# A change to a kernel

A Trainium2 kernel in raw Bass. Each change is traced through the code before it is run; then its result is given, and at the end why.

## The inputs

From the reference program:

~~~python
kernel_name = 'mk_gnn_resnorm_d1_gnn_r8_827ac8'
_drawn_inputs = setup_inputs
def setup_inputs(seed: int=0):
    np.random.seed(seed)
    _w = jnp.asarray
    def _rec_inputs():
        import jax
        import jax.numpy as jnp
        _gk = jax.random.key(seed)
        x = -0.000202 + 1 * jax.random.normal(jax.random.fold_in(_gk, 1), (12500, 64), jnp.float32)
        src = jax.random.randint(jax.random.fold_in(_gk, 2), (200000,), 0, 12500, jnp.int32)
        dst = jnp.minimum((12500 * jax.random.uniform(jax.random.fold_in(_gk, 3), (200000,)) ** 2.0).astype(jnp.int32), 99999)
        _o = jnp.argsort(dst, stable=True)
        src = src[_o]
        dst = dst[_o]
        edge_attr_41 = -0.000138925 + 0.999911 * jax.random.normal(jax.random.fold_in(_gk, 12), (200000, 41), jnp.float32)
        return (x, src, dst, edge_attr_41)
    x, src, dst, edge_attr_41 = _rec_inputs()
    def _L0_gnn_setup():
        import jax, jax.numpy as jnp
        import numpy as np
        N_NODES = 12500
        N_EDGES = 150000
        NODE_F = 64
        EDGE_F = 41
        EPS = 1e-05
        def _bn(x, gamma, beta):
            m = x.mean(axis=0)
            v = x.var(axis=0)
            return gamma * (x - m) * jax.lax.rsqrt(v + EPS) + beta
        key = jax.random.key(seed)
        ks = jax.random.split(key, 12)
        cat = 2 * NODE_F + EDGE_F
        return {'node_feats': jax.random.normal(ks[0], (N_NODES, NODE_F), dtype=jnp.float32), 'edge_feats': jax.random.normal(ks[1], (N_EDGES, EDGE_F), dtype=jnp.float32), 'src': jax.random.randint(ks[2], (N_EDGES,), 0, N_NODES, dtype=jnp.int32), 'dst': jax.random.randint(ks[3], (N_EDGES,), 0, N_NODES, dtype=jnp.int32), 'W1': jax.random.normal(ks[4], (NODE_F, cat), dtype=jnp.float32) / np.sqrt(cat), 'b1': jnp.zeros((NODE_F,), dtype=jnp.float32), 'W2': jax.random.normal(ks[5], (NODE_F, cat), dtype=jnp.float32) / np.sqrt(cat), 'b2': jnp.zeros((NODE_F,), dtype=jnp.float32), 'g1': jnp.ones((NODE_F,), dtype=jnp.float32), 'bt1': jnp.zeros((NODE_F,), dtype=jnp.float32), 'g2': jnp.ones((NODE_F,), dtype=jnp.float32), 'bt2': jnp.zeros((NODE_F,), dtype=jnp.float32), 'g3': jnp.ones((NODE_F,), dtype=jnp.float32), 'bt3': jnp.zeros((NODE_F,), dtype=jnp.float32)}
    _L0_gnn_all = _L0_gnn_setup()
    _L0_gnn_in = {k: v for k, v in _L0_gnn_all.items() if k in ('W1', 'b1', 'W2', 'b2', 'g1', 'bt1', 'g2', 'bt2', 'g3', 'bt3')}
    del _L0_gnn_all
    return {'x': x, 'src': src, 'dst': dst, 'edge_attr_41': edge_attr_41, 'L0_gnn_W1': _L0_gnn_in['W1'], 'L0_gnn_b1': _L0_gnn_in['b1'], 'L0_gnn_W2': _L0_gnn_in['W2'], 'L0_gnn_b2': _L0_gnn_in['b2'], 'L0_gnn_g1': _L0_gnn_in['g1'], 'L0_gnn_bt1': _L0_gnn_in['bt1'], 'L0_gnn_g2': _L0_gnn_in['g2'], 'L0_gnn_bt2': _L0_gnn_in['bt2'], 'L0_gnn_g3': _L0_gnn_in['g3'], 'L0_gnn_bt3': _L0_gnn_in['bt3']}
def setup_inputs(seed=0):
    import zlib
    import numpy as np
    out = dict(_drawn_inputs(seed))
    spreads = {'L0_gnn_b1': (0.0, 2.0),
     'L0_gnn_b2': (0.0, 0.1),
     'L0_gnn_g1': (1.0, 0.6),
     'L0_gnn_bt1': (0.0, 0.8),
     'L0_gnn_g2': (1.0, 0.6),
     'L0_gnn_bt2': (0.0, 2.0),
     'L0_gnn_g3': (1.0, 0.2),
     'L0_gnn_bt3': (0.0, 0.1)}
    factors = {}
    for name, (base, spread) in spreads.items():
        noise = np.random.default_rng([zlib.crc32(name.encode()), seed]).standard_normal(out[name].shape)
        drawn = base * np.exp(spread * noise) if base else spread * noise
        out[name] = jnp.asarray(drawn.astype(out[name].dtype))
    for name, factor in factors.items():
        out[name] = (out[name] * factor).astype(out[name].dtype)
    return out
~~~

## The kernel

This version passes the check below. Parts that the changes do not touch are left out, as marked.

~~~python
import numpy as np
import concourse.bass as bass
from concourse import mybir
from contextlib import ExitStack
F32 = mybir.dt.float32
I32 = mybir.dt.int32
ALU = mybir.AluOpType
ACT = mybir.ActivationFunctionType
AX = mybir.AxisListType
N_NODES, N_EDGES, F, EDGE_F = 12500, 200000, 64, 41
EPS = 1e-5
P = 128
HALF = 512
TILES = HALF // P
GROUPS = N_EDGES // (2 * HALF)
CHUNK = 3
CHUNKS = GROUPS // CHUNK
T_HALF = (N_EDGES - GROUPS * 2 * HALF) // 2
T_P = 80
T_TILES = T_HALF // T_P
HALVES = 2 * GROUPS + 2
MAIN = GROUPS * 2 * HALF
NODE_TILES = -(-N_NODES // P)
N_PAD = NODE_TILES * P
WIN = 84
WINDOWS = -(-N_NODES // WIN)
# ... lines 27 to 32 stand in the diff
PLAIN_MAX = 40.0
class Halves:
    def __init__(self, half, tile):
        self.half, self.tile, self.tiles = half, tile, half // tile
FULL, RAGGED = Halves(HALF, P), Halves(T_HALF, T_P)
def after(eng, sem, count):
    if isinstance(count, int) and count <= 0:
        return
    eng.wait_ge(sem, count)
def rounds(eng, total, slots, body):
    for s in range(slots):
        body(s, s, 0)
    turns = total // slots
    with eng.Fori(1, turns) as i:
        for s in range(slots):
            body(i * slots + s, s, i)
    for s in range(total - turns * slots):
        body(turns * slots + s, s, turns)
class Item:
    def __init__(self, c, slot, turn):
        self.c, self.slot, self.turn = c, slot, turn
        ragged = isinstance(c, int) and c == CHUNKS
        self.size, self.groups = (RAGGED, 1) if ragged else (FULL, CHUNK)
    def cols(self, buf):
        return buf[:] if self.size is FULL else buf[:, 0, 0:self.size.half]
def pipeline(eng, slots, lag, body):
    def step(t, s, turn):
        def back(k):
            c = t - k
            if isinstance(c, int) and not 0 <= c <= CHUNKS:
                return None
            return Item(c, (s - k) % slots, turn + (s - k) // slots)
        body(back)
    turns = CHUNKS // slots
    for t in range(2 * slots):
        step(t, t % slots, t // slots)
    with eng.Fori(2, turns) as i:
        for s in range(slots):
# ... lines 71 to 77 stand in the diff
        def dram(name, shape, dt=F32):
            return nc.dram_tensor(name, shape, dt, kind="Internal").ap()
        q_table = dram("q_table", [N_PAD, F])
        p_table = dram("p_table", [N_PAD, F])
        dst_f = dram("dst_f", [1, N_EDGES])
        base_f = dram("base_f", [1, HALVES])
        base_i = dram("base_i", [1, HALVES], I32)
# ... lines 85 to 88 left out
        def keep(name, shape, dt=F32):
            return ctx.enter_context(nc.sbuf_tensor(name, shape, dt))
        def sem(name):
            return ctx.enter_context(nc.semaphore(name))
# ... lines 93 to 111 left out
        bumps = sem("bumps")
        agg = keep("agg", [P, N_PAD])
        C_SLOTS = 12
        chunks = ctx.enter_context(ExitStack())
        s_all = chunks.enter_context(nc.sbuf_tensor("s_all", [P, C_SLOTS, CHUNK, HALF], F32))
        s_in = [s_all[:, s] for s in range(C_SLOTS)]
        EARLY = 8
        early = [agg[:, n * CHUNK * HALF:(n + 1) * CHUNK * HALF].rearrange("p (k w) -> p k w", k=CHUNK) for n in range(EARLY)]
        stage = ExitStack()
# ... lines 121 to 132 stand in the diff
            d_in = [d_two[s // 2][s % 2 * F:s % 2 * F + 1] for s in range(S)]
            near_one = [sb(f"near_one{s}", [P, TILES, WIN]) for s in range(S)]
            base_all = sb("base_all", [P, HALVES])
            z_sb = [sb(f"z_sb{s}", [P, HALF]) for s in range(S)]
            hot = sb("hot", [WIN, 2, HALF])
            qw_in = sb("qw_in", [WIN, F])
            w_edge = sb("w_edge", [2 * E_ROWS, P])
            w_rows = sb("w_rows", [P, P])
# ... lines 141 to 165 left out
            z_ps = [stage.enter_context(nc.psum_tensor(f"z_ps{s}", [P, HALF], F32)) for s in range(2)]
            xg_ps = [stage.enter_context(nc.psum_tensor(f"xg_ps{s}", [P, HALF], F32)) for s in range(2)]
            d_ps = stage.enter_context(nc.psum_tensor("d_ps", [P, 2, HALF], F32))
            q_ps = [stage.enter_context(nc.psum_tensor(f"q_ps{s}", [P, 4, 2 * F], F32)) for s in range(2)]
            p_ps = [z_ps[s][:].rearrange("p (b w) -> p b w", b=4) for s in range(2)]
            pair = q_ps[0][:, 0, :]
            iota_ps = q_ps[1][:].rearrange("p b w -> p (b w)")[:, 0:WIN]
            tiles_in, tiles_cast, places_made, iota_set, near_made = (
                sem(n) for n in ("tiles_in", "tiles_cast", "places_made", "iota_set", "near_made"))
            near_stored = [sem(f"near_stored{s}") for s in range(S)]
            src_in, dst_in, w_in, w_in2 = sem("src_in"), sem("dst_in"), sem("w_in"), sem("w_in2")
            x_loaded = [sem(f"x_loaded{n}") for n in range(BLOCKS)]
            q_stored = sem("q_stored")
# ... lines 179 to 184 stand in the diff
            q_loaded = [sem(f"q_loaded{s}") for s in range(S)]
            gathered = [sem(f"gathered{s}") for s in range(S)]
            z_stored = [sem(f"z_stored{s}") for s in range(S)]
            idx_ready, turned, xg_ready, dst_spread, hot_ready = (
                sem(n) for n in ("idx_ready", "turned", "xg_ready", "dst_spread", "hot_ready"))
            z_ready, z_copied, z_counted = sem("z_ready"), sem("z_copied"), sem("z_counted")
            z_ahead = sem("z_ahead")
# ... lines 192 to 202 stand in the diff
                sp.dma_start(src_idx[:], src_t).then_inc(src_in, 16)
                sp.dma_start(dst_hi, dst_h).then_inc(dst_in, 16)
                sp.dma_start(dst_ri[:], dst_hr).then_inc(dst_in, 16)
                sp.dma_start(w_q[:], w_dst).then_inc(w_in, 16)
                sp.dma_start(w_rows[:], w_src).then_inc(w_in, 16)
                sp.dma_start(b1_all[:], b1.partition_broadcast(P)).then_inc(w_in, 16)
                for n in range(BLOCKS):
                    sp.dma_start(x_in[n], xt[n]).then_inc(x_loaded[n], 16)
                sp.dma_start(dst_ti, dst_t).then_inc(tiles_in, 16)
                sp.dma_start(dst_tri, dst_r).then_inc(tiles_in, 16)
                sp.dma_start(src_idx_r[:], src_r).then_inc(w_in2, 16)
                sp.dma_start(w_edge[:], w_edges).then_inc(w_in2, 16)
                for n, v in enumerate((g1, bt1, g2, bt2, g3, bt3)):
                    for h in range(2):
                        sp.dma_start(gb[h * F:(h + 1) * F, n:n + 1], v.rearrange("(f a) -> f a", a=1)).then_inc(w_in2, 16)
# ... lines 218 to 220 left out
                sp.dma_start(dst_f[:, MAIN:].rearrange("a (p w) -> (a p) w", p=2), dst_rrf[:, 0, :]).then_inc(bases_out, 16)
# ... lines 222 to 227 left out
                sp.dma_start(base_s[:], base_i).then_inc(bases_in, 16)
                sp.dma_start(reach_row[:], reach).then_inc(bases_in, 16)
                sp.dma_start(base_all[:], base_f.rearrange("a h -> (a h)").partition_broadcast(P)).then_inc(bases_in, 16)
                def fetch_ahead(n):
# ... lines 232 to 248 stand in the diff
                        sp.dma_start(e_in[s][:, 0:size.half], e_ragged).then_inc(loaded[s], 16)
                    sp.dma_start(d_in[s][:, :, 0:size.half],
                                 dst_f[:, bass.ds(g * 2 * HALF, 2 * size.half)].rearrange("a (h w) -> a h w", h=2)).then_inc(loaded[s], 16)
                    if not general:
                        for h in range(2):
                            base = sp.value_load(base_s[:, bass.ds(g * 2 + h, 1)], min_val=0, max_val=N_PAD - WIN)
                            sp.dma_start(q_in[s][:, h, :], q_table[bass.ds(base, WIN), :]).then_inc(q_loaded[s], 16)
                    else:
                        with sp.Fori(0, WINDOWS) as w:
# ... lines 258 to 268 stand in the diff
                    for g in range(GROUPS + 1 - S, GROUPS):
                        store_near(g, g % S)
                    for s in range(S):
                        sp.wait_ge(near_stored[s], 16 * (-(-(GROUPS - s) // S)))
                    sp.wait_ge(z_ahead, 16 * (EARLY + C_SLOTS))
                sp.wait_ge(q_stored, 16 * BLOCKS)
                sp.wait_ge(flag_set, 1)
                spread = sp.value_load(flag[:], min_val=0, max_val=1)
                with sp.If(spread < 1):
                    all_groups(False)
                with sp.Else():
                    all_groups(True)
# ... lines 281 to 291 stand in the diff
                                                  in_offset=bass.IndirectOffsetOnAxis(ap=idx[s][0:size.tile, j:j + 1], axis=0)
                                                  ).then_inc(gathered[s], 16)
                for t in (ident, fold):
                    gp.memset(t[:], 0.0).then_inc(masks, 1)
                gp.memset(ones[:], 1.0).then_inc(made, 1)
                gp.iota(iota_row[:], [[1, WIN]], base=0, channel_multiplier=0, allow_small_or_imprecise_dtypes=True).then_inc(made, 1)
                gp.iota(iota_p[:], [[0, 1]], base=0, channel_multiplier=1, allow_small_or_imprecise_dtypes=True).then_inc(made, 1)
                gp.iota(win_col[:], [[WIN, WINDOWS]], base=0, channel_multiplier=1, allow_small_or_imprecise_dtypes=True).then_inc(made, 1)
                for n, (t, off) in enumerate(((ident, 0), (fold, 0), (fold, -F), (fold, F))):
                    gp.wait_ge(masks, 2 + n)
# ... lines 302 to 315 stand in the diff
                for n in range(BLOCKS):
                    pe.wait_ge(x_loaded[n], 16)
                    for i, part in enumerate(PARTS_OF_BLOCK):
                        after(pe, q_biased, 2 * n + i - 1)
                        for b in range(part.start, part.stop):
                            mm = pe.matmul(q_ps[i][:, b - part.start, :], x_in[n][:, b, :], w_q[:], start=True, stop=True)
                        mm.then_inc(projected, 1)
                        after(pe, p_copied, 2 * n + i - 1)
                        for b in range(part.start, part.stop):
                            mm = pe.matmul(p_ps[i][:, b - part.start, :], x_in[n][:, b, :], w_rows[:], start=True, stop=True)
                        mm.then_inc(p_projected, 1)
                pe.wait_ge(p_copied, 2 * BLOCKS)
                pe.wait_ge(w_in2, 14 * 16)
                pe.wait_ge(made, 4)
                pe.wait_ge(masks, 6)
                def window(s, w, which):
# ... lines 332 to 338 stand in the diff
                    for h in range(2):
                        mm = pe.matmul(d_ps[0:WIN, h, 0:w], ones[s % 2 * F:s % 2 * F + 1, 0:WIN], d_in[s][:, h, 0:w], start=True, stop=True)
                    mm.then_inc(dst_spread, 1)
                    after(pe, z_copied, g - 1)
                    pe.matmul(z_ps[s % 2][:, 0:w], w_edge[:], e_in[s][:, 0:w], start=True, stop=False)
                    if not general:
                        pe.wait_ge(q_loaded[s], 32 * turn + 32)
                        pe.wait_ge(hot_ready, g + 1)
                        window(s, w, lambda h: q_in[s][:, h, :]).then_inc(hot_used, 1)
                    else:
                        pe.sem_inc(bumps, 1)
                        with pe.Fori(0, WINDOWS) as k:
# ... lines 351 to 357 stand in the diff
                    if isinstance(g, int) and g < S:
                        after(pe, xg_ready, g - 1)
                        for t in range(size.tiles):
                            mm = pe.transpose(xg_ps[s % 2][:, t * size.tile:(t + 1) * size.tile], edges(t), eye)
                        mm.then_inc(turned, 1)
# ... lines 363 to 374 stand in the diff
                with pe.If(spread < 1):
                    all_groups(False)
                with pe.Else():
                    pe.sem_inc(win_used, 1)
                    all_groups(True)
            @blk.scalar
            def _(act):
                q_view, p_view = (table.rearrange("(p n b) f -> n p (b f)", p=P, b=2 * PAIRS) for table in (q_table, p_table))
                for n in range(BLOCKS):
                    for i, part in enumerate(PARTS_OF_BLOCK):
                        act.wait_ge(p_projected, 2 * n + i + 1)
                        act.activation(p_out[n][:, part, :], p_ps[i][:, 0:part.stop - part.start, :], ACT.Copy).then_inc(p_copied, 1)
                    act.wait_ge(p_copied, 2 * n + 2)
                    act.dma_start(p_view[n], p_out[n].rearrange("p b f -> p (b f)")).then_inc(p_stored, 16)
# ... lines 389 to 394 left out
                def copy_z(g, s, turn, size):
                    act.wait_ge(z_ready, g + 1)
                    after(act, z_counted, g - S + 1)
                    after(act, z_stored[s], 16 * turn)
                    act.activation(z_sb[s][:, 0:size.half], z_ps[s % 2][:, 0:size.half], ACT.Copy).then_inc(z_copied, 1)
# ... lines 400 to 411 stand in the diff
                act.wait_ge(aggr, 3)
                act.activation(tmp[:, 7:8], tmp[:, 6:7], ACT.Sqrt).then_inc(rooted, 1)
                act.preload_act_table_set("sigmoid_and_others")
            @blk.vector
            def _(v):
                def indices(g, s):
                    v.tensor_copy(idx[s][:], src_idx[:, bass.ds(g, 1), :].rearrange("p a j -> p (a j)")).then_inc(idx_ready, 1)
# ... lines 419 to 429 left out
                for lo in (low, low_r):
                    v.tensor_scalar(lo[:, 0, :], lo[:, 0, :], float(N_PAD - WIN), None, ALU.min).then_inc(prep, 1)
# ... lines 432 to 436 left out
                v.sem_inc(lows, 1)
                for n in range(BLOCKS):
                    for i, part in enumerate(PARTS_OF_BLOCK):
                        pairs = part.stop - part.start
                        v.wait_ge(projected, 2 * n + i + 1)
                        v.tensor_tensor(q_out[n][:, part, :].rearrange("p b (h f) -> p (b h) f", f=F),
                                        q_ps[i][:, 0:pairs, :].rearrange("p b (h f) -> p (b h) f", f=F),
                                        b1_all[:].rearrange("p (a f) -> p a f", a=1).broadcast_to([P, 2 * pairs, F]), ALU.add).then_inc(q_biased, 1)
# ... lines 445 to 447 left out
                v.tensor_scalar(node_col[:], base_all[:], iota_p[:], None, ALU.add).then_inc(prep, 1)
# ... lines 449 to 457 left out
                v.tensor_tensor(rel[:].rearrange("p g (h t) -> p g h t", h=2), dst_tf[:].rearrange("p g (h t) -> p g h t", h=2),
                                base_all[:, 0:2 * GROUPS].rearrange("p (g h a) -> p g h a", h=2, a=1).broadcast_to([P, GROUPS, 2, TILES]),
                                ALU.subtract).then_inc(places_made, 1)
                v.tensor_tensor(rel_r[:].rearrange("p (h t) -> p h t", h=2), dst_rf[:].rearrange("p (h t) -> p h t", h=2),
                                base_all[0:T_P, 2 * GROUPS:].rearrange("p (h a) -> p h a", a=1).broadcast_to([T_P, 2, T_TILES]),
                                ALU.subtract).then_inc(places_made, 1)
                v.wait_ge(places_made, 2)
                v.wait_ge(iota_set, 1)
                def near_of(g, s, turn):
                    shape = [P, TILES, WIN]
                    after(v, near_stored[s], 16 * turn)
# ... lines 469 to 475 stand in the diff
                        for h in range(2):
                            hots = v.tensor_scalar(hot[:, h, 0:size.half], d_ps[0:WIN, h, 0:size.half],
                                                   node_col[0:WIN, bass.ds(g * 2 + h, 1)], None, ALU.is_equal)
                        hots.then_inc(hot_ready, 1)
                    else:
                        v.sem_inc(bumps, 1)
                        with v.Fori(0, WINDOWS) as k:
                            v.wait_ge(win_used, g * WINDOWS + k + 1)
                            for h in range(2):
                                hots = v.tensor_scalar(hot[:, h, 0:size.half], d_ps[0:WIN, h, 0:size.half],
                                                       win_col[0:WIN, bass.ds(k, 1)], None, ALU.is_equal)
# ... lines 487 to 505 stand in the diff
                    v.tensor_scalar(summary[:, 0:1], tmp[:, 10:11], 0.0, float(COUNTED * HALF), ALU.mult, ALU.add).then_inc(summed_up, 1)
                    v.tensor_copy(summary[:, 1:2], tmp[:, 10:11]).then_inc(summed_up, 1)
                    v.tensor_scalar(summary[:, 2:3], tmp[:, 11:12], float(COUNTED * HALF), None, ALU.mult).then_inc(summed_up, 1)
                    for g in range(COUNTED, GROUPS):
                        group(g, g % S, FULL, general, g + S < GROUPS)
                        near_of(g, g % S, g // S)
                        if g + S == GROUPS:
                            v.tensor_copy(idx[g % S][0:T_P, 0:2 * T_TILES], src_idx_r[:]).then_inc(idx_ready, 1)
# ... lines 514 to 526 left out
        with stage:
            def sb(name, shape, dt=F32):
                return stage.enter_context(nc.sbuf_tensor(name, shape, dt))
# ... lines 530 to 533 left out
            z_loaded = [sem(f"z_loaded{s}") for s in range(S)]
            r_loaded, gated, s_counted = sem("r_loaded"), sem("gated"), sem("s_counted")
            aggr, paired, rooted, bn2_steps = sem("aggr2"), sem("paired2"), sem("rooted2"), sem("bn2_steps")
# ... lines 537 to 539 left out
            ones_set, high_steps, high_set, highs = (sem(n) for n in ("ones_set", "high_steps", "high_set", "highs"))
# ... lines 541 to 551 left out
            def _(sp):
                def load(n, c, s, turn):
                    if isinstance(n, int) and n < S:
                        return
                    after(sp, s_counted, EARLY + last_in_slot(n, c) + 1)
                    sp.dma_start(s_in[s], chunk_of(c)).then_inc(z_loaded[s], 16)
# ... lines 558 to 560 left out
            def _(act):
# ... lines 562 to 573 left out
            def _(gp):
# ... lines 575 to 578 left out
            def _(v):
                for n in range(EARLY):
                    v.wait_ge(gated, n + 1)
                    for k in range(CHUNK):
                        ins = v.bn_stats(stats[:, (C_SLOTS + n) * CHUNK + k, :], early[n][:, k, :])
                    ins.then_inc(s_counted, 1)
                def count(n, c, s, turn):
                    v.wait_ge(gated, EARLY + n + 1)
                    for k in range(CHUNK):
                        ins = v.bn_stats(stats[:, bass.ds(c * CHUNK + k, 1), :].rearrange("p a k -> p (a k)"), s_in[s][:, k, :])
# ... lines 589 to 608 left out
            def _(pe):
# ... lines 610 to 614 left out
        with stage:
            def sb(name, shape, dt=F32):
                return stage.enter_context(nc.sbuf_tensor(name, shape, dt))
            H, BATCH = 6, 6
# ... lines 619 to 628 left out
            sum_ps = [stage.enter_context(nc.psum_tensor(f"sum_ps{s}", [P, 512], F32)) for s in range(CHUNK)]
# ... lines 630 to 650 left out
            def _(sp):
# ... lines 652 to 663 left out
            def _(act):
# ... lines 665 to 689 left out
            def _(gp):
# ... lines 691 to 697 left out
            def _(pe):
                def window_sums(m, k, hots):
                    n = m.size
                    for t in range(n.tiles):
                        for h in range(2):
                            mm = pe.matmul(sum_ps[k][h * F:(h + 1) * F, 0:WIN], h_rows[m.slot % 2][0:n.tile, k, t, h * F:(h + 1) * F],
                                           hots[0:n.tile, h * n.tiles + t, :], start=(t == 0), stop=(t == n.tiles - 1))
                    return mm
                def step(back, general):
                    if m := back(2):
                        pe.wait_ge(h_ready, m.c + 1)
                        for k in range(m.groups):
                            after(pe, rows_ready, m.c * CHUNK + k - 3)
                            for t in range(m.size.tiles):
                                mm = pe.transpose(turn_of(m, k)[0:m.size.tile, t, :], h_buf[m.slot % H][:, k, t * m.size.tile:(t + 1) * m.size.tile], ident[:])
# ... lines 713 to 733 left out
            def _(v):
# ... lines 735 to 745 left out
                def add(m, k, h, base):
# ... lines 747 to 765 left out
                def bases_of(m):
                    row = base_c[:, m.c, 0:2 * m.groups]
                    _, bases = nc.values_load_multi_w_load_instructions(
                        row, engines=[mybir.EngineType.DVE], min_val=0, max_val=N_PAD - WIN,
                        skip_runtime_bounds_check_because="the bases are clipped to this range where they are made")
                    return bases
                def all_plain():
# ... lines 773 to 775 left out
                    for t in range(CHUNKS + 4):
                        rows, sums, hots = item(t - 2), item(t - 3), item(t - 1)
# ... lines 778 to 791 left out
                def step_general(back):
# ... lines 793 to 797 left out
                    if m := back(3):
                        part = win_rel[0:m.size.tile, 0:2 * m.size.tiles]
# ... lines 800 to 825 left out
        with stage:
            def sb(name, shape, dt=F32):
                return stage.enter_context(nc.sbuf_tensor(name, shape, dt))
            S, V = 4, 3
# ... lines 830 to 846 left out
            y_ps = [stage.enter_context(nc.psum_tensor(f"y_ps{s}", [P, 512], F32)) for s in range(S)]
# ... lines 848 to 860 left out
            def _(sp):
# ... lines 862 to 867 left out
            def _(gp):
# ... lines 869 to 882 left out
                for n in range(N):
                    part = inv_dev[n % S][:, 0:width(n)]
# ... lines 885 to 891 left out
            def _(pe):
                for n in range(N):
                    after(pe, f_counted, n - S + 1)
                    after(pe, f_copied, n - S + 1)
                    for h in range(2):
                        mm = pe.matmul(y_ps[n % S][h * F:(h + 1) * F, 0:width(n)], fold[:, 0:F],
# ... lines 898 to 918 left out
            def _(act):
# ... lines 920 to 928 left out
                def invert(n):
                    part = inv_dev[n % S][:, 0:width(n)]
# ... lines 931 to 943 left out
            def _(v):
# ... lines 945 to 954 left out
                for n in range(N):
                    part = refine[n % V][:, 0:width(n)]
                    v.wait_ge(inv_squared, n + 1)
                    v.scalar_tensor_tensor(part, var_ps[n % V][:, 0:width(n)], eps[:], part, ALU.add, ALU.mult).then_inc(multiplied, 1)
                    v.scalar_tensor_tensor(y[:, PARTS[n]], y_ps[n % S][:, 0:width(n)], shift[:], inv_dev[n % S][:, 0:width(n)],
                                           ALU.add, ALU.mult).then_inc(divided, 1)
                    v.wait_ge(multiplied, n + 1)
                    v.tensor_scalar(part, part, -0.5, 1.5, ALU.mult, ALU.add).then_inc(refined, 1)
# ... lines 963 to 967 left out
def norm_coefficients(v, stats, counted, count, gamma, beta, coef, tmp, pair, aggr, paired, rooted, steps):
    n = [0]
    def step(ins):
        n[0] += 1
        ins.then_inc(steps, 1)
# ... lines 973 to 975 left out
    v.sem_inc(aggr, 1)
# ... lines 977 to 981 left out
    v.sem_inc(aggr, 1)
    v.wait_ge(paired, 2)
    step(v.tensor_scalar(tmp[:, 6:7], pair[:, 1:2], 0.5, EPS, ALU.mult, ALU.add))
    v.sem_inc(aggr, 1)
# ... lines 986 to 990 left out
def kernel(**inputs):
    import concourse.bacc as bacc
    from concourse.bass_utils import run_bass_kernel_spmd
    a = {k: np.asarray(v) for k, v in inputs.items()}
    x, src, dst, e = a["x"], a["src"], a["dst"], a["edge_attr_41"]
    w1 = a["L0_gnn_W1"]
    x_pad = np.zeros((N_PAD, F), x.dtype)
    x_pad[:N_NODES] = x
    xt = x_pad.reshape(P, BLOCKS, PAIRS, 2, F).transpose(1, 3, 4, 2, 0).reshape(BLOCKS, P, PAIRS, P)
    def by_half(v, width):
        return v.reshape(2, -1, width).transpose(0, 2, 1).reshape(2 * width, -1)
# ... lines 1002 to 1007 stand in the diff
    e_ragged = np.zeros((2, E_ROWS, T_HALF), e.dtype)
    e_ragged[:, :EDGE_F] = e[MAIN:].reshape(2, T_HALF, EDGE_F).transpose(0, 2, 1)
    w_src = np.zeros((2, F, 2, F), w1.dtype)
    w_dst = np.zeros((2, F, 2, F), w1.dtype)
    w_edges = np.zeros((2, E_ROWS, 2, F), w1.dtype)
    for h in range(2):
        w_edges[h, :EDGE_F, h] = w1[:, 2 * F:].T
# ... lines 1015 to 1021 stand in the diff
        "e_main": e_main.reshape(GROUPS, 2 * E_ROWS, HALF), "e_ragged": e_ragged.reshape(2 * E_ROWS, T_HALF),
        "x": x, "w_dst": w_dst.reshape(P, P), "w_src": w_src.reshape(P, P), "w_edges": w_edges.reshape(2 * E_ROWS, P), "b1": a["L0_gnn_b1"],
        "g1": a["L0_gnn_g1"], "bt1": a["L0_gnn_bt1"], "g2": a["L0_gnn_g2"], "bt2": a["L0_gnn_bt2"],
        "g3": a["L0_gnn_g3"], "bt3": a["L0_gnn_bt3"],
    }
    arrays = {k: np.ascontiguousarray(v) for k, v in arrays.items()}
    nc = bacc.Bacc("TRN2", target_bir_lowering=False, num_devices=1)
    args = [nc.dram_tensor(k, v.shape, mybir.dt.from_np(v.dtype), kind="ExternalInput").ap() for k, v in arrays.items()]
# ... lines 1030 to 1033 left out
~~~

## The check

Each version is built for the chip and then run in the instruction-level simulator with its race detector on. The run must end, and the outputs must be finite and agree with the reference within bounds. A version can fail by a data race, a semaphore race, a deadlock, NaN or inf, wrong values, a read of memory that it has not written, or a refusal by the build. The simulator fills memory that was never written with NaN and refuses most reads of bytes that still belong to an earlier tile. The race detector takes semaphore waits and drains, with what follows from them, as order. Queue order serves between TensorE's matmuls and transposes, except in the row-tile case below; on another engine it does not order a compute instruction's write after an earlier compute instruction's read, whatever the distance. It also counts as data races, when nothing orders them, two engines on one PSUM bank and 32-partition quadrant, reads included; two matmuls from different row tiles of one tiling mode into one bank and quadrant; and two Pool instructions in which different Q7 cores both read or both write the same 16 partitions, the cores being counted from each operand's start partition. A wait on an engine's compute instruction covers its earlier compute instructions. Most reads of SBUF or PSUM bytes last written under another tensor's name are refused, padding included.

## Change 1, to the kernel above

~~~diff
--- before.py
+++ after.py
@@ -27,6 +27,10 @@
 PAIRS = 7
 BLOCKS = NODE_TILES // (2 * PAIRS)
 PARTS_OF_BLOCK = [slice(0, 4), slice(4, PAIRS)]
+SLOTS = 4
+BY_HAND = P // (2 * SLOTS)
+HAND = range(3, 43)
+PIECES = 16
 E_ROWS = 48
 D_ROWS, D_HALVES = 78, 5
 EXP_CAP = 1e18
@@ -71,7 +75,7 @@
             step(i * slots + s, s, i)
     for t in range(turns * slots, CHUNKS + 1 + lag):
         step(t, t % slots, t // slots)
-def build(nc, xt, x_nodes, src_t, src_r, dst_t, dst_r, dst_h, dst_hr, e_main, e_ragged,
+def build(nc, xt, x_low, x_high, hand_src, x_nodes, src_t, src_r, dst_t, dst_r, dst_h, dst_hr, e_main, e_ragged,
           x, w_dst, w_src, w_edges, b1, g1, bt1, g2, bt2, g3, bt3, out):
     ctx = ExitStack()
     with ctx:
@@ -121,12 +125,16 @@
         with stage:
             def sb(name, shape, dt=F32):
                 return stage.enter_context(nc.sbuf_tensor(name, shape, dt))
-            S = 4
+            S = SLOTS
             src_idx = sb("src_idx", [P, GROUPS, 2 * TILES], I32)
             src_idx_r = sb("src_idx_r", [T_P, 2 * T_TILES], I32)
             idx = [sb(f"idx{s}", [P, 2 * TILES], I32) for s in range(S)]
             rows = [sb(f"rows{s}", [P, TILES, 2, F]) for s in range(S)]
             xg = [sb(f"xg{s}", [P, HALF]) for s in range(2)]
+            low_table = s_all[:].rearrange("p s k w -> p (s k w)")[:, 0:N_PAD]
+            high_table = agg
+            hand_idx = [sb(f"hand_idx{s}", [1, 4 * BY_HAND], I32) for s in range(S)]
+            xh = sb("xh", [P, P])
             e_in = [sb(f"e_in{s}", [2 * E_ROWS, HALF]) for s in range(S)]
             q_in = [sb(f"q_in{s}", [WIN, 2, F]) for s in range(S)]
             d_two = [sb(f"d_two{n}", [F + 1, 2, HALF]) for n in range(S // 2)]
@@ -179,6 +187,8 @@
             projected, q_biased = sem("projected"), sem("q_biased")
             p_projected, p_copied, p_stored = sem("p_projected"), sem("p_copied"), sem("p_stored")
             hot_used = sem("hot_used")
+            tables_in, by_dve, by_act = sem("tables_in"), sem("by_dve"), sem("by_act")
+            hand_loaded = [sem(f"hand_loaded{s}") for s in range(S)]
             dst_cast, lows, bases_out, bases_in, flag_set = (sem(n) for n in ("dst_cast", "lows", "bases_out", "bases_in", "flag_set"))
             made, masks, prep = sem("made"), sem("masks"), sem("prep")
             loaded = [sem(f"loaded{s}") for s in range(S)]
@@ -192,11 +202,39 @@
             win_loaded, win_hot, win_used = sem("win_loaded"), sem("win_hot"), sem("win_used")
             aggr, paired, rooted, bn1_steps = sem("aggr"), sem("paired"), sem("rooted"), sem("bn1_steps")
             R_SLOT, R_TURN = GROUPS % S, GROUPS // S
-            FETCH_AT = GROUPS // S * S - 32
+            FETCH_AT = HAND.stop * S
             COUNTED = GROUPS // S * S - S
             summary = stats[:, COUNTED - 1, 3:6]
             late_stats = stats[:].rearrange("p g k -> p (g k)")[:, COUNTED * 6 - 3:]
             summed_up = sem("summed_up")
+            class Turns:
+                def __init__(self, first, stop, by_hand, before):
+                    self.first, self.stop, self.by_hand, self.before = first, stop, by_hand, before
+                def tiles_by_dma(self, s, size=FULL):
+                    return size.tiles - (1 if self.by_hand and s == S - 1 else 0)
+                def gathered(self, s, turn, size=FULL):
+                    done = self.before[s] + (turn - self.first) * 2 * self.tiles_by_dma(s)
+                    return 16 * (done + 2 * self.tiles_by_dma(s, size))
+                def part(self, s, turn):
+                    return (turn - self.first) * S + s + 1
+            def following(first, stop, by_hand, turns=None):
+                before = [0] * S
+                if turns:
+                    before = [turns.before[s] + (turns.stop - turns.first) * 2 * turns.tiles_by_dma(s) for s in range(S)]
+                return Turns(first, stop, by_hand, before)
+            EARLIER = following(0, HAND.start, False)
+            WITH_HAND = following(HAND.start, HAND.stop, True, EARLIER)
+            LATER = following(HAND.stop, R_TURN, False, WITH_HAND)
+            HAND_DONE = (len(HAND) + 1) * S
+            def all_turns(eng, body, stop=R_TURN):
+                for s in range(S):
+                    body(s, s, 0, EARLIER)
+                for turns in (EARLIER, WITH_HAND, LATER):
+                    if turns.by_hand:
+                        eng.wait_ge(tables_in, 2 * PIECES * 16)
+                    with eng.Fori(max(turns.first, 1), min(turns.stop, stop)) as i:
+                        for s in range(S):
+                            body(i * S + s, s, i, turns)
             blk = stage.enter_context(nc.Block())
             @blk.sync
             def _(sp):
@@ -232,17 +270,36 @@
                     c = C_SLOTS + n
                     for s in range(S):
                         sp.wait_ge(z_stored[s], 16 * (-(-((c + 1) * CHUNK - s) // S)))
+                    sp.wait_ge(by_dve, HAND_DONE)
+                    sp.wait_ge(by_act, HAND_DONE)
                     sp.dma_start(early[n] if n < EARLY else s_in[n - EARLY], chunk_of(c)).then_inc(z_ahead, 16)
                 def store_near(g, s):
                     sp.wait_ge(near_made, g + 1)
                     sp.dma_start(near_mem[bass.ds(g, 1)].rearrange("a p w -> (a p) w"),
                                  near_one[s][:].rearrange("p t n -> p (t n)")).then_inc(near_stored[s], 16)
-                def load(g, s, size, general):
+                def load_tables(n):
+                    if n == 0:
+                        sp.wait_ge(p_stored, 16 * BLOCKS)
+                        sp.wait_ge(places_made, 2)
+                    w = N_PAD // PIECES
+                    for table, x_t in ((low_table, x_low), (high_table, x_high)):
+                        sp.dma_start(table[:, n * w:(n + 1) * w], x_t[:, n * w:(n + 1) * w]).then_inc(tables_in, 16)
+                def load_hand(s, turn):
+                    part = WITH_HAND.part(s, turn)
+                    sp.wait_ge(by_dve, part)
+                    sp.wait_ge(by_act, part)
+                    sp.dma_start(hand_idx[s][:], hand_src[bass.ds(turn, 1), s]).then_inc(hand_loaded[s], 16)
+                def load(g, s, size, general, hand_turn=None):
                     if isinstance(g, int) and FETCH_AT <= g < FETCH_AT + EARLY + C_SLOTS:
                         fetch_ahead(g - FETCH_AT)
+                    if isinstance(g, int) and S <= g < S + PIECES // 2:
+                        load_tables(2 * (g - S))
+                        load_tables(2 * (g - S) + 1)
                     after(sp, z_ready, g - S + 1)
                     if not isinstance(g, int) or g >= S:
                         store_near(g - S, s)
+                    if hand_turn is not None:
+                        load_hand(s, hand_turn)
                     if size is FULL:
                         sp.dma_start(e_in[s][:], e_main[bass.ds(g, 1)].rearrange("a r w -> (a r) w")).then_inc(loaded[s], 16)
                     else:
@@ -258,11 +315,11 @@
                             sp.wait_ge(win_used, g * WINDOWS + w + 1)
                             sp.dma_start(qw_in[:], q_table[bass.ds(w * WIN, WIN), :]).then_inc(win_loaded, 16)
                 def all_groups(general):
-                    for g in range(S):
-                        load(g, g, FULL, general)
-                    with sp.Fori(1, FETCH_AT // S) as i:
+                    for g in range(HAND.start * S):
+                        load(g, g % S, FULL, general)
+                    with sp.Fori(HAND.start, HAND.stop) as i:
                         for s in range(S):
-                            load(i * S + s, s, FULL, general)
+                            load(i * S + s, s, FULL, general, i)
                     for g in range(FETCH_AT, GROUPS):
                         load(g, g % S, FULL, general)
                     load(GROUPS, R_SLOT, RAGGED, general)
@@ -281,11 +338,11 @@
                 sp.nop()
             @blk.gpsimd
             def _(gp):
-                def gather(g, s, size, table):
+                def gather(g, s, size, table, tiles):
                     gp.wait_ge(idx_ready, g + 1)
                     after(gp, z_ready, g - S + 1)
                     gp.sem_inc(bumps, 1)
-                    for t in range(size.tiles):
+                    for t in range(tiles):
                         for h in range(2):
                             j = h * size.tiles + t
                             gp.indirect_dma_start(out=rows[s][0:size.tile, t, h, :], out_offset=None, in_=table,
@@ -302,14 +359,15 @@
                     gp.affine_select(out=t[:], in_=t[:], compare_op=ALU.not_equal, fill=1.0, base=off,
                                      pattern=[[-1, P]], channel_multiplier=1).then_inc(masks, 1)
                 for g in range(S):
-                    gather(g, g, FULL, x)
+                    gather(g, g, FULL, x, TILES)
                 gp.wait_ge(p_stored, 16 * BLOCKS)
-                with gp.Fori(1, R_TURN) as i:
-                    for s in range(S):
-                        gather(i * S + s, s, FULL, p_table)
+                for turns in (EARLIER, WITH_HAND, LATER):
+                    with gp.Fori(max(turns.first, 1), turns.stop) as i:
+                        for s in range(S):
+                            gather(i * S + s, s, FULL, p_table, turns.tiles_by_dma(s))
                 for g in range(R_TURN * S, GROUPS):
-                    gather(g, g % S, FULL, p_table)
-                gather(GROUPS, R_SLOT, RAGGED, p_table)
+                    gather(g, g % S, FULL, p_table, TILES)
+                gather(GROUPS, R_SLOT, RAGGED, p_table, T_TILES)
             @blk.tensor
             def _(pe):
                 pe.wait_ge(w_in, 48)
@@ -332,7 +390,7 @@
                     for h in range(2):
                         mm = pe.matmul(z_ps[s % 2][h * F:(h + 1) * F, 0:w], which(h), hot[:, h, 0:w], start=False, stop=False)
                     return mm
-                def group(g, s, turn, size, general):
+                def group(g, s, turn, turns, size, general):
                     w = size.half
                     pe.wait_ge(loaded[s], 32 * turn + 32)
                     after(pe, hot_ready, g)
@@ -351,7 +409,7 @@
                             pe.wait_ge(win_loaded, (g * WINDOWS + k + 1) * 16)
                             pe.wait_ge(win_hot, g * WINDOWS + k + 1)
                             window(s, w, lambda h: qw_in[:]).then_inc(win_used, 1)
-                    pe.wait_ge(gathered[s], turn * 2 * TILES * 16 + 2 * size.tiles * 16)
+                    pe.wait_ge(gathered[s], turns.gathered(s, turn, size))
                     def edges(t):
                         return rows[s][0:size.tile, t, :, :].rearrange("p h f -> p (h f)")
                     eye = ident[0:size.tile, 0:size.tile]
@@ -363,12 +421,19 @@
                         pe.wait_ge(xg_ready, g + 1)
                         mm = pe.matmul(z_ps[s % 2][:, 0:w], w_rows[:], xg[s % 2][:, 0:w], start=False, stop=True)
                     else:
-                        for t in range(size.tiles):
+                        by_dma = turns.tiles_by_dma(s, size)
+                        for t in range(by_dma):
                             mm = pe.matmul(z_ps[s % 2][:, t * size.tile:(t + 1) * size.tile], edges(t), eye, start=False, stop=(t == size.tiles - 1))
+                        if by_dma < size.tiles:
+                            pe.wait_ge(by_dve, turns.part(s, turn) + S)
+                            pe.wait_ge(by_act, turns.part(s, turn) + S)
+                            mm = pe.matmul(z_ps[s % 2][:, by_dma * P:], w_rows[:], xh[:], start=False, stop=True)
                     mm.then_inc(z_ready, 1)
                 def all_groups(general):
-                    rounds(pe, GROUPS, S, lambda g, s, turn: group(g, s, turn, FULL, general))
-                    group(GROUPS, R_SLOT, R_TURN, RAGGED, general)
+                    all_turns(pe, lambda g, s, turn, turns: group(g, s, turn, turns, FULL, general))
+                    for g in range(R_TURN * S, GROUPS):
+                        group(g, g % S, R_TURN, LATER, FULL, general)
+                    group(GROUPS, R_SLOT, R_TURN, LATER, RAGGED, general)
                     pair_sums(pe, fold, tmp, pair, aggr, paired)
                 pe.wait_ge(flag_set, 1)
                 spread = pe.value_load(flag[:], min_val=0, max_val=1)
@@ -400,12 +465,28 @@
                     act.wait_ge(z_copied, g + 1)
                     to = edge_mem[bass.ds(g, 1)].rearrange("a p w -> (a p) w") if size is FULL else edge_mem_r
                     act.dma_start(to, z_sb[s][:, 0:size.half]).then_inc(z_stored[s], 16)
-                def rows_and_z(g, s, turn, size):
+                def gather_by_hand(s, turn):
+                    act.wait_ge(hand_loaded[s], 16 * (turn - HAND.start + 1))
+                    act.sem_inc(bumps, 1)
+                    _, places = nc.values_load_multi_w_load_instructions(
+                        hand_idx[s][:, 2 * BY_HAND:], engines=[mybir.EngineType.Activation], min_val=0, max_val=N_NODES - 1,
+                        skip_runtime_bounds_check_because="src holds rows of x")
+                    for j in range(BY_HAND):
+                        col = (2 * s + 1) * BY_HAND + j
+                        ins = act.activation(xh[:, col:col + 1], low_table[:, bass.ds(places[2 * j], 1)], ACT.Identity,
+                                             bias=high_table[:, bass.ds(places[2 * j + 1], 1)])
+                    ins.then_inc(by_act, 1)
+                def rows_and_z(g, s, turn, turns, size):
                     if isinstance(g, int) and g < S:
                         copy_rows(g, s, size)
+                    if turns.by_hand:
+                        gather_by_hand(s, turn)
                     copy_z(g, s, turn, size)
-                rounds(act, GROUPS, S, lambda g, s, turn: rows_and_z(g, s, turn, FULL))
-                rows_and_z(GROUPS, R_SLOT, R_TURN, RAGGED)
+                act.sem_inc(by_act, S)
+                all_turns(act, lambda g, s, turn, turns: rows_and_z(g, s, turn, turns, FULL))
+                for g in range(R_TURN * S, GROUPS):
+                    rows_and_z(g, g % S, R_TURN, LATER, FULL)
+                rows_and_z(GROUPS, R_SLOT, R_TURN, LATER, RAGGED)
                 act.preload_act_table_set("sqrt_and_others")
                 for s in range(S):
                     act.wait_ge(z_stored[s], 16 * (GROUPS // S + (s <= R_SLOT)))
@@ -469,7 +550,18 @@
                     v.tensor_tensor(near_one[s][:], iota_ps.rearrange("p (a n) -> p a n", a=1).broadcast_to(shape),
                                     rel[:, bass.ds(g, 1), 0:TILES].rearrange("p a (t n) -> p (a t) n", n=1).broadcast_to(shape),
                                     ALU.is_equal).then_inc(near_made, 1)
-                def group(g, s, size, general, more):
+                def gather_by_hand(s, turn):
+                    v.wait_ge(hand_loaded[s], 16 * (turn - HAND.start + 1))
+                    v.sem_inc(bumps, 1)
+                    _, places = nc.values_load_multi_w_load_instructions(
+                        hand_idx[s][:, 0:2 * BY_HAND], engines=[mybir.EngineType.DVE], min_val=0, max_val=N_NODES - 1,
+                        skip_runtime_bounds_check_because="src holds rows of x")
+                    for j in range(BY_HAND):
+                        col = 2 * s * BY_HAND + j
+                        ins = v.tensor_tensor(xh[:, col:col + 1], low_table[:, bass.ds(places[2 * j], 1)],
+                                              high_table[:, bass.ds(places[2 * j + 1], 1)], ALU.add)
+                    ins.then_inc(by_dve, 1)
+                def group(g, s, size, general, more, hand_turn=None):
                     v.wait_ge(dst_spread, g + 1)
                     if not general:
                         after(v, hot_used, g)
@@ -487,19 +579,19 @@
                             hots.then_inc(win_hot, 1)
                         v.wait_ge(win_hot, g * WINDOWS + WINDOWS)
                         v.sem_inc(hot_ready, 1)
+                    if hand_turn is not None:
+                        gather_by_hand(s, hand_turn)
                     if more:
                         v.wait_ge(z_ready, g + 1)
                         indices(g + S, s)
                     v.wait_ge(z_copied, g + 1)
                     v.bn_stats(stats[:, bass.ds(g, 1), :].rearrange("p a k -> p (a k)"), z_sb[s][:, 0:size.half]).then_inc(z_counted, 1)
                 def all_groups(general):
-                    for g in range(S):
-                        group(g, g, FULL, general, True)
-                        near_of(g, g, 0)
-                    with v.Fori(1, GROUPS // S - 1) as i:
-                        for s in range(S):
-                            group(i * S + s, s, FULL, general, True)
-                            near_of(i * S + s, s, i)
+                    def full(g, s, turn, turns):
+                        group(g, s, FULL, general, True, turn if turns.by_hand else None)
+                        near_of(g, s, turn)
+                    v.sem_inc(by_dve, S)
+                    all_turns(v, full, GROUPS // S - 1)
                     v.wait_ge(z_counted, COUNTED)
                     v.bn_aggr(tmp[:, 10:12], stats[:, 0:COUNTED, :]).then_inc(summed_up, 1)
                     v.wait_ge(summed_up, 1)
@@ -1002,6 +1094,11 @@
     def by_tile(v):
         return v[:MAIN].reshape(GROUPS, 2, TILES, P).transpose(3, 0, 1, 2), v[MAIN:].reshape(2, T_TILES, T_P).transpose(2, 0, 1)
     src_t, src_r = by_tile(src)
+    by_hand = src[:MAIN].reshape(GROUPS, 2, TILES, P)[SLOTS - 1:GROUPS // SLOTS * SLOTS:SLOTS, :, TILES - 1]
+    hand_src = by_hand.transpose(0, 2, 1).reshape(-1, SLOTS, 4 * BY_HAND)
+    x_low, x_high = np.zeros((P, N_PAD), x.dtype), np.zeros((P, N_PAD), x.dtype)
+    x_low[:F, :N_NODES] = x.T
+    x_high[F:, :N_NODES] = x.T
     dst_t, dst_r = by_tile(dst)
     e_main = np.zeros((GROUPS, 2, E_ROWS, HALF), e.dtype)
     e_main[:, :, :EDGE_F] = e[:MAIN].reshape(GROUPS, 2, HALF, EDGE_F).transpose(0, 1, 3, 2)
@@ -1015,7 +1112,7 @@
         w_src[h, :, h] = w1[:, :F].T
         w_dst[h, :, h] = w1[:, F:2 * F].T
     arrays = {
-        "xt": xt, "x_nodes": by_half(x, F),
+        "xt": xt, "x_low": x_low, "x_high": x_high, "hand_src": hand_src, "x_nodes": by_half(x, F),
         "src_t": src_t.reshape(P, GROUPS, 2 * TILES), "src_r": src_r.reshape(T_P, 2 * T_TILES),
         "dst_t": dst_t.reshape(P, GROUPS, 2 * TILES), "dst_r": dst_r.reshape(T_P, 2 * T_TILES), "dst_h": dst[:MAIN].reshape(D_ROWS, D_HALVES, HALF),
         "dst_hr": dst[MAIN:].reshape(2, 1, T_HALF),
~~~

### Trace

1. The hunks, in the order of the diff.
 - Constants: `SLOTS` 4, `BY_HAND` 128/8 = 16, `HAND` 3..42, `PIECES` 16.
 - `build` takes `x_low`, `x_high`, `hand_src`.
 - SBUF: `low_table` is a view of `s_all`, `high_table` is `agg`. New are `hand_idx[4]` of [1,64] and `xh` of [128,128].
 - Semaphores: `tables_in`, `by_dve`, `by_act`, `hand_loaded[4]`.
 - `FETCH_AT` goes from 160 to 172; `Turns` and `all_turns` replace `rounds`.
 - SP: `fetch_ahead` waits for the hand work; `load_tables` and `load_hand` are added; the loop split moves.
 - Pool: slot 3 gathers three tiles in hand turns.
 - PE: new `gathered` counts and a matmul from `xh`.
 - ACT and DVE: `gather_by_hand`, each after an initial increment of 4.
 - Host: the three new arrays.

2. Sizes. GROUPS = 195, R_TURN = 48, R_SLOT = 3, T_HALF = 160, T_TILES = 2, N_PAD = 12544. `s_all` has 12·3·512 = 18432 columns, so a 12544-column view fits, and `agg` is exactly 12544 wide. Growth is 512 + 4·256 = 1536 B per partition. The allocations in lines 141 to 165 are left out, so no total can be formed.

3. Host layout. `[SLOTS - 1:GROUPS // SLOTS * SLOTS:SLOTS, :, TILES - 1]` takes groups 3, 7, ..., 191, tile 3: shape (48,2,128). After the transpose and reshape it is (48,4,64). Slot s holds edges 32s..32s+31 as pairs (half 0, half 1). DVE takes entries 0..31, so 16 edges into columns 32s+j. ACT takes 32..63 into 32s+16+j. Four slots fill all 128 columns, and row `turn` is group 4·turn+3. `hand_src[bass.ds(turn, 1), s]` is [1,64], matching `hand_idx[s]`. Types are int32 on both sides.

4. Are the values right? `x_low` has x.T on partitions 0..63 and zeros above; `x_high` is the reverse. Their sum at two columns is the transposed row pair. `w_rows.T @ xh` is the product that the first four groups form from `xg`, and that `p_table` holds for the others. The output columns 384..511 are tile 3. The opening `w_edge` matmul with `start=True` covers the whole bank, and the last writes tile 3 with `stop=True`. Values agree.

5. `gathered` counts. EARLIER: turn 2 gives 16·(16+8) = 384. WITH_HAND, slot 3: before 24, turn 3 gives 16·30 = 480, turn 42 gives 16·(24+234+6) = 4224. LATER, slot 3: before 264, turn 43 gives 16·272 = 4352. Ragged turn 48 gives 16·(264+40+4) = 4928. Pool issues 8 per turn, then 6 in slot 3, then 8, then 4: 24+240+40+4 = 308, times 16 = 4928. The other slots remain at 8 per turn. Each wait is the complete count, and the next gather of that slot waits for `z_ready`. Tile 3 of `rows[3]` is not read in hand turns, since PE loops over `by_dma` = 3.

6. Loop cover. PE and ACT run turn 0, Fori 1..2, 3..42, 43..47, then 192..194 and 195. DVE stops at 47, so its last loop is 43..46, and COUNTED = 188 begins the unrolled rest. SP runs 0..11 unrolled, 12..171 in the loop, then 172..195. Pool covers 1..47 and the rest. No group is missed or repeated.

7. Table loading. SP calls it for g = 4..11 with pieces 0..15, 784 columns each; 32 DMAs give 512 = `2 * PIECES * 16`. All engines wait for the full 512 before turn 3. Could earlier scratch in these buffers still be in use? `load_tables(0)` waits for `p_stored` of all blocks and `places_made` 2; SP has already waited for `q_stored` and `flag_set`. `p_stored` follows `p_copied`, hence the last projection reads of x; `places_made` follows DVE's preparation. Where `x_in` and the cast buffers live is left out. A long-lived buffer such as `rel` could not sit there, because the earlier code already overwrote `s_all` and nearly all of `agg` from group 160, while `near_of` reads `rel` to the end.

8. `hand_idx` reuse. `part(s, turn)` = (turn−3)·4+s+1. With the initial 4, slot s of turn−1 brings `by_dve` to 4+(turn−4)·4+s+1, the same number. Both `by_dve` and `by_act` are awaited, so the new DMA follows the register loads and columns of the preceding turn. At turn 3 the initial 4 satisfies 1..4. Each consumer waits for 16·(turn−2) on its slot's own semaphore, one DMA at a time. Each counter has only one engine incrementing it.

9. `xh`: write, read, overwrite. PE waits for `part(3, turn) + 4` = (turn−3)·4+8, which is 4 plus four slots for each turn finished, so 8 at turn 3 and 164 at turn 42. Can DVE overwrite columns 0..15 for turn t+1 during the read? It first waits for `dst_spread` 4t+5, incremented by a PE matmul issued after the `xh` matmul; the Trainium skill's TensorE page has matmuls complete in program order. ACT has passed `copy_z(4t+3)`, which waits for `z_ready` 4t+4, the increment on that very matmul. DVE and ACT write disjoint columns. This closes.

10. Deadlock? In group 4t+3 PE waits for DVE and ACT. DVE reaches its hand part after `dst_spread` and after publishing `hot_ready` (or all windows), before its own `z_ready` wait. ACT reaches it before `copy_z(4t+3)`, after a copy of group 4t+2 already produced. SP's `load_hand` needs only turn t−1's parts and precedes the `loaded` DMA of that same group, so it cannot depend on PE's slot 3 of turn t. No cycle.

11. Overwriting the tables by prefetch. Groups 172..191 call `fetch_ahead(0..19)`, exactly 20, meeting `16 * (EARLY + C_SLOTS)`. Each call waits for HAND_DONE = 41·4 = 164, the final value of both counters, reached in group 171. Chunks to 31 need groups to 95, long stored. The final reads of both tables are therefore ordered before the DMA.

12. Operand legality. DVE `tensor_tensor` reads two SBUF inputs, both starting at partition 0, so the skill's VectorE quadrant warning does not apply. ACT computes func(in + bias) with a [128,1] pointer bias, and the ScalarE page permits that. Identity is a filler function available in every table set. Column indices are at most 12499. Is a register offset in the bias accepted, and are 32 loaded values per engine within its registers? DVE already uses a register-offset pointer scalar, `node_col[0:WIN, bass.ds(g * 2 + h, 1)]`, but the register count is not stated by the Trainium skill. That remains an open builder risk, with no printed line against it.

13. Weighing. Counts, layouts and reuse waits all close. The riskiest new access is the rewriting of `xh` under PE's read, closed by `v.wait_ge(dst_spread, g + 1)` and by ACT's `z_ready` wait. Residual risk is register pressure from 32 live indices and hidden scratch placement. The forecast is a pass.

Verdict before the run: it passes the check (chance of passing: 78 in 100).

### Result

The version passed the check. It also gave the right result on a Trainium2 chip.

## Why change 1 passed

A near version deadlocked:

~~~text
DeadlockException: Deadlock detected!
simulate(): machine quiescent with 5 timeline(s) still parked — deadlock:
  Core 0: SP waits for DVE, DVE waits for PE, PE waits for SP.
  The program has branches, so an instruction said to be still to come may never run.
  Core 0: SP is stuck at I-551 (EventSemaphore, just before kernel.py:291): by_dve (Sem129) is 4 and must be >= 5. DVE I-6543 (TensorTensor, kernel.py:561) would add 1, but comes 39 instructions after I-6322, where DVE is stuck; 8 more instructions would add to it.
[cut]
~~~

From that version to this one:

~~~diff
--- before.py
+++ after.py
@@ -217,5 +217,5 @@
                     return 16 * (done + 2 * self.tiles_by_dma(s, size))
                 def part(self, s, turn):
-                    return (turn - self.first + 1) * S + s + 1
+                    return (turn - self.first) * S + s + 1
             def following(first, stop, by_hand, turns=None):
                 before = [0] * S
~~~

The tightest place is the hand-index handshake: SP may refill `hand_idx[s]` only after DVE and ACT finish that slot's previous turn, yet it must not wait for work that needs this refill. `return (turn - self.first) * S + s + 1`, with `v.sem_inc(by_dve, S)` and `act.sem_inc(by_act, S)`, does both. At turn 3 SP asks for 1 to 4 and the counters stand at 4. At turn 4, slot 0, it asks for 5, the value after slot 0 of turn 3.

The near version adds one turn, so `part(0, 3)` is 5. Its message shows exactly that: `by_dve (Sem129) is 4 and must be >= 5`. The missing increment is DVE's `tensor_tensor`, which lies beyond the point where DVE is stuck. DVE waits for PE, likely in `v.wait_ge(dst_spread, g + 1)`. PE waits for SP, likely in `pe.wait_ge(loaded[s], 32 * turn + 32)`, whose DMAs SP issues after `load_hand`.

PE's wait `turns.part(s, turn) + S` moves too. In the passing version it is 8 at turn 3, the value after that turn's four slots; in the near version it would be 12, a wait that its run never reached.

The deciding rule, that a wait must be reachable without the waiter's own later work, comes from the code and the message.

The trace in hindsight. Step 8 decided it: "At turn 3 the initial 4 satisfies 1..4" is the margin that the near version lost. Step 10 adds that SP needs only the turn before, and step 9 checks PE's 8 and 164; those numbers recount correctly.

Step 7 is false in "all engines wait for the full 512 before turn 3": that wait is in `all_turns`, called by PE, ACT and DVE, but not by SP or Pool. Pool does not touch the tables, so the conclusion stands.

The result settles the doubts of step 12 about register count and a register offset in the bias, and that the allocations fit. Steps 2 and 7 rested partly on left-out lines: the space total and where the earlier scratch lives.

To carry over. When a loop gains a buffer refill gated by a consumer's counter, evaluate the wait at the first turn against the counter's initial value, then at the next turn against the previous use of the same slot, and recheck any other wait that shares the formula.
